# A change to a kernel

A Trainium2 kernel in Tile for eight cores. Each change is traced through the code before it is run; then its result is given, and at the end why.

## The inputs

From the reference program:

~~~python
kernel_name = 'mk_adj_preln_d1_adj_r2_39692c'
_drawn_inputs = setup_float32
def setup_float32(seed: int=0):
    np.random.seed(seed)
    _w = jnp.asarray
    def _rec_inputs():
        import jax
        import jax.numpy as jnp
        _gk = jax.random.key(0)
        x = -0.001547 + 1.001 * jax.random.normal(jax.random.fold_in(_gk, 1), (64, 128, 128), jnp.float32)
        _w = (1.0 + jnp.arange(128, dtype=jnp.float32)) ** (-0.5)
        _w = _w / _w.mean()
        _pij = jnp.clip(0.125 * _w[:, None] * _w[None, :], 0.0, 1.0)
        _a = jax.random.uniform(jax.random.fold_in(_gk, 2), (64, 128, 128)) < _pij
        _a = jnp.logical_or(_a, jnp.swapaxes(_a, -1, -2))
        _a = jnp.logical_or(_a, jnp.eye(128, dtype=bool))
        _af = _a.astype(jnp.float32)
        _af = _af * jax.random.uniform(jax.random.fold_in(_gk, 3), (64, 128, 128), jnp.float32, 0.05, 4.99997)
        adj = _af
        return (x, adj)
    x, adj = _rec_inputs()
    def _L0_gnn_setup():
        import jax, jax.numpy as jnp
        import numpy as np
        B, N, NAB, NF, NG = (8, 128, 128, 128, 64)
        CUTOFF = 5.0
        LN2 = float(np.log(2.0))
        def ssp(x):
            return jax.nn.softplus(x) - LN2
        key = jax.random.key(0)
        ks = jax.random.split(key, 12)
        r = jax.random.normal(ks[0], (B, N, NAB), dtype=jnp.float32)
        e = jax.random.uniform(ks[1], (B, N, N), dtype=jnp.float32) * CUTOFF
        A = (jax.random.uniform(ks[2], (B, N, N)) < 0.3).astype(jnp.float32)
        s = 0.05
        W1 = jax.random.normal(ks[3], (NF, NG), dtype=jnp.float32) * s
        b1 = jnp.zeros((NF,), jnp.float32)
        W2 = jax.random.normal(ks[4], (NF, NF), dtype=jnp.float32) * s
        b2 = jnp.zeros((NF,), jnp.float32)
        Wa = jax.random.normal(ks[5], (NF, NAB), dtype=jnp.float32) * s
        Wd1 = jax.random.normal(ks[6], (NAB, NF), dtype=jnp.float32) * s
        bd1 = jnp.zeros((NAB,), jnp.float32)
        Wd2 = jax.random.normal(ks[7], (NAB, NAB), dtype=jnp.float32) * s
        bd2 = jnp.zeros((NAB,), jnp.float32)
        return {'r': r, 'e': e, 'A': A, 'W1': W1, 'b1': b1, 'W2': W2, 'b2': b2, 'Wa': Wa, 'Wd1': Wd1, 'bd1': bd1, 'Wd2': Wd2, 'bd2': bd2}
    _L0_gnn_all = _L0_gnn_setup()
    _L0_gnn_in = {k: v for k, v in _L0_gnn_all.items() if k in ('W1', 'b1', 'W2', 'b2', 'Wa', 'Wd1', 'bd1', 'Wd2', 'bd2')}
    del _L0_gnn_all
    return {'x': x, 'adj': adj, 'L0_gnn_W1': _L0_gnn_in['W1'], 'L0_gnn_b1': _L0_gnn_in['b1'], 'L0_gnn_W2': _L0_gnn_in['W2'], 'L0_gnn_b2': _L0_gnn_in['b2'], 'L0_gnn_Wa': _L0_gnn_in['Wa'], 'L0_gnn_Wd1': _L0_gnn_in['Wd1'], 'L0_gnn_bd1': _L0_gnn_in['bd1'], 'L0_gnn_Wd2': _L0_gnn_in['Wd2'], 'L0_gnn_bd2': _L0_gnn_in['bd2']}
def setup_float32(seed=0):
    import zlib
    import numpy as np
    out = dict(_drawn_inputs(seed))
    spreads = {'L0_gnn_b1': (0.0, 0.1),
     'L0_gnn_b2': (0.0, 0.1),
     'L0_gnn_bd1': (0.0, 0.346),
     'L0_gnn_bd2': (0.0, 0.1)}
    factors = {}
    for name, (base, spread) in spreads.items():
        noise = np.random.default_rng([zlib.crc32(name.encode()), seed]).standard_normal(out[name].shape)
        drawn = base * np.exp(spread * noise) if base else spread * noise
        out[name] = jnp.asarray(drawn.astype(out[name].dtype))
    for name, factor in factors.items():
        out[name] = (out[name] * factor).astype(out[name].dtype)
    return out
def setup_inputs():
    return {k: jnp.asarray(v).astype(jnp.bfloat16) for k, v in setup_float32(0).items()}
~~~

## The kernel

This version passes the check below.

~~~python
import math
import numpy as np
import ml_dtypes
from concourse import mybir
import concourse.bass as bass
AF = mybir.ActivationFunctionType
OP = mybir.AluOpType
BF = mybir.dt.bfloat16
F32 = mybir.dt.float32
I32 = mybir.dt.int32
NB = 8
LN2 = math.log(2.0)
WIDTH = 5.0 / 63.0
GSCALE = math.sqrt(0.5) / WIDTH
MAGIC = 8388608.0
CH = 7
NG = 5
NS = NG * CH
NV = NG * 128
def input_shard_spec():
    return {
        "x": (("core_a", "core_b", "hbm"), None, None),
        "adj": (("core_a", "core_b", "hbm"), None, None),
    }
def kernel(tc, ins, outs):
    nc = tc.nc
    x, adj = ins["x"], ins["adj"]
    out = outs[0]
    bf = ml_dtypes.bfloat16
    ar = np.arange(128)
    cst_np = np.zeros((128, 128 * 7), np.float32)
    cst_np[:, 0:128] = np.eye(128)
    cst_np[:, 128:256] = (ar[:, None] <= ar[None]) - 256.0 * np.eye(128)
    cst_np[:, 256:384] = ar[:, None] < ar[None]
    cst_np[0, 384:512] = ar
    cst_np[0, 512:768] = -16.0
    cst_np[:, 768:896] = 1.0
    cst_d = nc.inline_tensor(cst_np.astype(bf), name="cst_bf")
    fc_np = np.zeros((128, NV + 8), np.float32)
    fc_np[:, 0:NV] = np.arange(NV)[None]
    fc_np[:, NV : NV + NG] = 16.0 * (7 - 128.0 * np.arange(NG)[None])
    fc_np[:, NV + NG] = -GSCALE * WIDTH * (ar % 64)
    fc_d = nc.inline_tensor(fc_np, name="cst_f32")
    sel_np = np.zeros((NG * 8, NS, 64), np.float32)
    for k in range(NS):
        sel_np[(k // CH) * 8 + k % CH, k, :] = 1.0
    sel_d = nc.inline_tensor(sel_np.reshape(NG * 8, NS * 64).astype(bf), name="cst_sel")
    with (
        tc.sbuf_pool(name="const", bufs=1) as cp,
        tc.sbuf_pool(name="work", bufs=1) as wp,
        tc.sbuf_pool(name="keys", bufs=12) as kp,
        tc.sbuf_pool(name="scat", bufs=36) as sp,
        tc.sbuf_pool(name="hbuf", bufs=3) as hp,
        tc.psum_pool(name="psA", bufs=2) as psA,
        tc.psum_pool(name="psZ", bufs=3) as psZ,
        tc.psum_pool(name="psY", bufs=1) as psY,
    ):
        adjN = cp.tile([128, NB, 128], BF, name="adjN")
        nc.sync.dma_start(out=adjN[:], in_=adj.rearrange("b i j -> i b j"))
        cst = cp.tile([128, 896], BF, name="cst")
        nc.scalar.dma_start(out=cst[:], in_=cst_d[:, :])
        fc = cp.tile([128, NV + 8], F32, name="fc")
        nc.gpsimd.dma_start(out=fc[:], in_=fc_d[:, :])
        xN = cp.tile([128, NB, 128], BF, name="xN")
        nc.sync.dma_start(out=xN[:], in_=x.rearrange("b i j -> i b j"))
        sel = cp.tile([NG * 8, NS * 64], BF, name="sel")
        nc.scalar.dma_start(out=sel[:], in_=sel_d[:, :])
        wraw = cp.tile([128, 5, 128], BF, name="wraw")
        nc.sync.dma_start(out=wraw[:, 0, 0:64], in_=ins["L0_gnn_W1"][:, :])
        nc.sync.dma_start(out=wraw[:, 0, 64:128], in_=ins["L0_gnn_W1"][:, :])
        for n, k in enumerate(("W2", "Wa", "Wd1", "Wd2")):
            nc.gpsimd.dma_start(out=wraw[:, n + 1, :], in_=ins["L0_gnn_" + k][:, :])
        bcol = cp.tile([128, 2], BF, name="bcol")
        for n, k in enumerate(("b1", "bd1")):
            nc.sync.dma_start(out=bcol[:, n : n + 1], in_=ins["L0_gnn_" + k].rearrange("(p o) -> p o", o=1))
        brow = cp.tile([1, 2, 128], BF, name="brow")
        for n, k in enumerate(("b2", "bd2")):
            nc.sync.dma_start(out=brow[:, n, :], in_=ins["L0_gnn_" + k].rearrange("(o f) -> o f", o=1))
        xR = cp.tile([128, 2, 512], BF, name="xR")
        nc.gpsimd.dma_start(
            out=xR[:].rearrange("p g (k e) -> p g k e", k=4),
            in_=x.rearrange("(g b) (i k) e -> (b i) g k e", g=2, k=4),
        )
        ident = cst[:, 0:128]
        Upm = cst[:, 128:256]
        Ust = cst[:, 256:384]
        rowl = cst[:, 384:512]
        rowr = cst[:, 512:768]
        ones = cst[:, 768:896]
        iota = fc[:, 0:NV]
        goff = fc[:, NV : NV + NG]
        offb = fc[:, NV + NG : NV + NG + 1]
        warm = cp.tile([128, 1], BF, name="warm")
        nc.vector.memset(warm[:], 0.0)
        nc.scalar.activation(warm[:], warm[:], AF.Derivative_Erf)
        nz = cp.tile([128, NB, 128], BF, name="nz")
        nc.vector.tensor_scalar(nz[:], adjN[:], 0.0, None, OP.not_equal)
        dg = psZ.tile([128, NB], F32, name="dg", tag="z")
        for b in range(NB):
            nc.tensor.matmul(dg[:, b : b + 1], nz[:, b, :], ones[:, 0:1], start=True, stop=True)
        nch = cp.tile([128, NB], F32, name="nch")
        nchb = cp.tile([128, NB], BF, name="nchb")
        nc.vector.tensor_scalar(nch[:], dg[:], float(CH // 2), 1.0 / CH, OP.add, OP.mult)
        nc.vector.tensor_scalar(nch[:], nch[:], MAGIC, None, OP.add)
        nc.vector.tensor_scalar(nchb[:], nch[:], MAGIC, None, OP.subtract)
        bps = psZ.tile([128, 2, NB], F32, name="bps", tag="z")
        nc.tensor.matmul(bps[:, 0, :], Ust, nchb[:], start=True, stop=True)
        nc.tensor.matmul(bps[:, 1, :], ones, nchb[:], start=True, stop=True)
        nm1 = cp.tile([128, NB], F32, name="nm1")
        nc.vector.tensor_scalar(nm1[:], nchb[:], -1.0, None, OP.add)
        nsq = cp.tile([128, NB], F32, name="nsq")
        nc.vector.tensor_tensor(nsq[:], nchb[:], nchb[:], OP.mult)
        nmid = cp.tile([128, NB], F32, name="nmid")
        nc.vector.scalar_tensor_tensor(nmid[:], bps[:, 0, :], -2.0, nm1[:], OP.mult, OP.subtract)
        b16 = cp.tile([128, NB], F32, name="b16")
        nc.vector.tensor_scalar(b16[:], bps[:, 0, :], 16.0, None, OP.mult)
        rel = cp.tile([128, NB, NG], BF, name="rel")
        nc.vector.tensor_tensor(
            rel[:], b16[:].unsqueeze(2).to_broadcast([128, NB, NG]),
            goff.unsqueeze(1).to_broadcast([128, NB, NG]), OP.add,
        )
        X = [cp.tile([128, 4, 256], BF, name=f"X{gm}") for gm in range(2)]
        Pm = [cp.tile([128, NV], BF, name=f"Pm{b}") for b in range(NB)]
        def columns(gm):
            aT = psA.tile([128, 4, 128], BF, name="aT", tag="mm")
            dc = psA.tile([128, 4, 128], F32, name="dc", tag="mm")
            for b4 in range(4):
                nc.tensor.transpose(aT[:, b4, :], adjN[:, 4 * gm + b4, :], ident)
            nc.scalar.copy(X[gm][:, :, 0:128], aT[:])
            for b4 in range(4):
                nc.tensor.matmul(dc[:, b4, :], nz[:, 4 * gm + b4, :], Upm, start=True, stop=True)
            ch = wp.tile([128, 4, 128], F32, name="ch")
            nc.vector.tensor_scalar(ch[:], dc[:], 1.0 / CH, MAGIC + 52.0, OP.mult, OP.add)
            nc.vector.tensor_scalar(ch[:], ch[:], MAGIC, 9.0, OP.subtract, OP.mult)
            nc.vector.tensor_tensor(X[gm][:, :, 128:256], ch[:], dc[:], OP.add)
        def onehot(b):
            sq = wp.tile([128, NV], BF, name="sq")
            nc.scalar.activation(sq[:], iota, AF.Square, bias=nmid[:, b : b + 1], scale=2.0)
            nc.vector.tensor_scalar(Pm[b][:], sq[:], nsq[:, b : b + 1], None, OP.is_lt)
        kc = [cp.tile([128, 4, NG, 8], F32, name=f"kc{gm}") for gm in range(2)]
        Dm = [[cp.tile([128, 4, 128], BF, name=f"Dm{gm}_{g}") for g in range(NG)] for gm in range(2)]
        A2P = [[cp.tile([128, 4, 128], BF, name=f"A2P{gm}_{g}") for g in range(NG)] for gm in range(2)]
        eT = [cp.tile([NG * 8, 4, 128], BF, name=f"eT{gm}") for gm in range(2)]
        def gather(gm, bp, g):
            pg = psZ.tile([128, 2, 2, 128], F32, name="pg", tag="z")
            pm = [Pm[4 * gm + 2 * bp + bb][:, 128 * g : 128 * g + 128] for bb in range(2)]
            for bb in range(2):
                nc.tensor.matmul(
                    pg[:, :, bb, :], pm[bb], X[gm][:, 2 * bp + bb, :].rearrange("p (k i) -> p k i", k=2),
                    start=bb == 0, stop=False,
                )
            for bb in range(2):
                b = 4 * gm + 2 * bp + bb
                nc.tensor.matmul(
                    pg[:, 1, bb, :], pm[bb], rel[:, b, g : g + 1].to_broadcast([128, 128]), start=False, stop=False
                )
            nc.tensor.matmul(pg[:, 1], rowl, rowr, start=False, stop=True)
            key = kp.tile([128, 2, 128], F32, name="key")
            kv = key[:].rearrange("p b i -> p (b i)").bitcast(BF).rearrange("p (b i t) -> p b i t", b=2, t=2)
            dm = Dm[gm][g][:, 2 * bp : 2 * bp + 2, :]
            nc.vector.tensor_scalar(key[:].bitcast(I32), pg[:, 1].bitcast(I32), -2147483648, None, OP.bitwise_or)
            nc.scalar.copy(kv[:, :, :, 0], pg[:, 0])
            nc.gpsimd.tensor_copy(dm, kv[:, :, :, 1])
            for bb in range(2):
                nc.vector.max(kc[gm][:, 2 * bp + bb, g, :], key[:, bb, :])
            nc.gpsimd.tensor_tensor(A2P[gm][g][:, 2 * bp : 2 * bp + 2, :], kv[:, :, :, 0], kv[:, :, :, 0], OP.mult)
        def etrans(gm):
            pt = psZ.tile([NG * 8, 4, 128], BF, name="pt", tag="z")
            for b4 in range(4):
                ev = kc[gm][:, b4].rearrange("p g s -> p (g s)").bitcast(BF).rearrange("p (s t) -> p s t", t=2)[:, :, 0]
                nc.tensor.transpose(pt[:, b4, :], ev, ident)
            nc.scalar.copy(eT[gm][:], pt[:])
        units = [((0, k), (0, k + 1)) for k in range(0, NS - 1, 2)]
        units += [((0, NS - 1), (1, NS - 1))]
        units += [((1, k), (1, k + 1)) for k in range(0, NS - 1, 2)]
        G = {}
        def gauss(u0, n):
            pa = psA.tile([128, 2, 512], F32, name="pa", tag="mm")
            gt = cp.tile([128, 2, 512], BF, name=f"g{u0}")
            for d in range(n):
                (ga, ka), (gb, kb) = units[u0 + d]
                G[u0 + d] = gt[:, d, :]
                if ga == gb:
                    nc.tensor.matmul(
                        pa[:, d, :], sel[:, 64 * ka : 64 * ka + 128], eT[ga][:].rearrange("p b v -> p (b v)"),
                        start=True, stop=True,
                    )
                else:
                    for h, (gg, kk) in enumerate(units[u0 + d]):
                        nc.tensor.matmul(
                            pa[64 * h : 64 * h + 64, d, :], sel[:, 64 * kk : 64 * kk + 64],
                            eT[gg][:].rearrange("p b v -> p (b v)"), start=True, stop=True, tile_position=(0, 64 * h),
                        )
            nc.scalar.activation(gt[:, 0:n, :], pa[:, 0:n, :], AF.Derivative_Erf, bias=offb, scale=GSCALE)
        S = {}
        def scatter(gm, k, eng):
            g, s = divmod(k, CH)
            st = sp.tile([128, 4, 128], BF, name="S")
            S[gm, k] = st
            nc.vector.tensor_scalar(st[:], Dm[gm][g][:], -1.0 - s, None, OP.is_equal)
            eng.tensor_tensor(st[:], st[:], A2P[gm][g][:], OP.mult)
        mv = cp.tile([128, NB, 2], F32, name="mv")
        sd = cp.tile([128, NB], F32, name="sd")
        vv = cp.tile([128, NB], F32, name="vv")
        def stats():
            for b in range(NB):
                st = wp.tile([128, 6], F32, name="st")
                nc.vector.bn_stats(st[:], xN[:, b, :])
                nc.vector.bn_aggr(mv[:, b, :], st[:])
            nc.vector.tensor_scalar(vv[:], mv[:, :, 1], 1e-5, None, OP.add)
            nc.vector.tensor_scalar(sd[:].bitcast(I32), vv[:].bitcast(I32), 1, None, OP.logical_shift_right)
            nc.vector.tensor_scalar(sd[:].bitcast(I32), sd[:].bitcast(I32), -1.0, float(0x5F3759DF), OP.mult, OP.add)
            for _ in range(4):
                nt = wp.tile([128, NB], F32, name="nt")
                nc.gpsimd.tensor_tensor(nt[:], sd[:], sd[:], OP.mult)
                nc.gpsimd.tensor_tensor(nt[:], nt[:], vv[:], OP.mult)
                nc.gpsimd.tensor_scalar(nt[:], nt[:], -0.5, 1.5, OP.mult, OP.add)
                nc.gpsimd.tensor_tensor(sd[:], sd[:], nt[:], OP.mult)
        columns(0)
        for b in range(4):
            onehot(b)
        stats()
        for bp in range(2):
            for g in range(NG):
                gather(0, bp, g)
        etrans(0)
        bc = cp.tile([128, 2], F32, name="bc")
        nc.gpsimd.tensor_copy(bc[:], bcol[:])
        wT = cp.tile([128, 5, 128], BF, name="wT")
        wps = psZ.tile([128, 5, 128], BF, name="wps", tag="z")
        for n in range(5):
            nc.tensor.transpose(wps[:, n, :], wraw[:, n, :], ident)
        nc.scalar.activation(wT[:, 0, :], wps[:, 0, :], AF.Copy, scale=math.sqrt(math.pi) / 2.0)
        nc.scalar.copy(wT[:, 1:5, :], wps[:, 1:5, :])
        W1p = cp.tile([128, 2, 128], BF, name="W1p")
        nc.gpsimd.memset(W1p[:], 0.0)
        for h in range(2):
            hp64 = slice(64 * h, 64 * h + 64)
            nc.gpsimd.tensor_copy(W1p[hp64, h, :], wT[hp64, 0, :])
        W1T, W2T, WaT, Wd1T, Wd2T = (wT[:, n, :] for n in range(5))
        bpp = psZ.tile([128, 2, 2, 128], F32, name="bpp", tag="z")
        for n, wt in enumerate((W2T, Wd2T)):
            nc.tensor.matmul(bpp[:, 0, n, :], ones, wt, start=True, stop=True)
            nc.tensor.matmul(bpp[:, 1, n, :], ones[0:1, :], brow[0:1, n, :], start=True, stop=True)
        brep = cp.tile([128, 2, 128], F32, name="brep")
        nc.vector.tensor_copy(brep[:], bpp[:, 1])
        nc.vector.scalar_tensor_tensor(brep[:], bpp[:, 0], -LN2, brep[:], OP.mult, OP.add)
        xb = cp.tile([128, 2, 4, 128], F32, name="xb")
        rf = [cp.tile([128, 4, 128], BF, name=f"rf{gm}") for gm in range(2)]
        rfb = [cp.tile([128, 4, 128], BF, name=f"rfb{gm}") for gm in range(2)]
        A2T = [cp.tile([128, 4, 128], BF, name=f"A2T{gm}") for gm in range(2)]
        rfP = [[cp.tile([128, 4, 128], BF, name=f"rfP{gm}_{g}") for g in range(NG)] for gm in range(2)]
        def features(gm):
            bs = slice(4 * gm, 4 * gm + 4)
            xc = wp.tile([128, 4, 128], F32, name="xc")
            nc.gpsimd.tensor_tensor(xc[:], xN[:, bs, :], mv[:, bs, 0:1].to_broadcast([128, 4, 128]), OP.subtract)
            r0 = wp.tile([128, 4, 128], BF, name="r0")
            nc.gpsimd.tensor_tensor(r0[:], xc[:], sd[:, bs].unsqueeze(2).to_broadcast([128, 4, 128]), OP.mult)
            pt = psZ.tile([128, 4, 128], BF, name="ptx", tag="z")
            for b4 in range(4):
                nc.tensor.transpose(pt[:, b4, :], r0[:, b4, :], ident)
            rT = wp.tile([128, 4, 128], BF, name="rT")
            nc.scalar.activation(rT[:], pt[:], AF.Relu)
            prf = psZ.tile([128, 4, 128], F32, name="prf", tag="z")
            for b4 in range(4):
                nc.tensor.matmul(prf[:, b4, :], rT[:, b4, :], WaT, start=True, stop=True)
            nc.scalar.copy(rf[gm][:], prf[:])
            nc.gpsimd.tensor_tensor(
                rfb[gm][:], rf[gm][:], brep[:, 0, :].unsqueeze(1).to_broadcast([128, 4, 128]), OP.mult
            )
            nc.gpsimd.tensor_tensor(A2T[gm][:], X[gm][:, :, 0:128], X[gm][:, :, 0:128], OP.mult)
        def gather_rf(gm, g):
            pf = psZ.tile([128, 4, 128], F32, name="pf", tag="z")
            for b4 in range(4):
                nc.tensor.matmul(
                    pf[:, b4, :], Pm[4 * gm + b4][:, 128 * g : 128 * g + 128], rf[gm][:, b4, :], start=True, stop=True
                )
            nc.scalar.copy(rfP[gm][g][:], pf[:])
        for b in range(4, 8):
            onehot(b)
        columns(1)
        for u in range(0, 16, 2):
            gauss(u, 2)
            if u < 10:
                gather(1, 0, u // 2)
                gather(1, 1, u // 2)
        etrans(1)
        for gm in range(2):
            features(gm)
            for g in range(NG):
                gather_rf(gm, g)
        for u in range(16, 34, 2):
            gauss(u, 2)
        gauss(34, 1)
        for k in range(NS):
            scatter(0, k, nc.gpsimd if k % 3 == 2 else nc.vector)
        scatter(1, NS - 1, nc.gpsimd)
        every = [cp.tile([128, 8, 512], BF, name=f"every{gm}") for gm in range(2)]
        yps = {}
        cnt = {}
        def ybegin(gm):
            y = psY.tile([128, 4, 128], F32, name="yps", tag="y")
            yps[gm] = y
            for b4 in range(4):
                nc.tensor.matmul(y[:, b4, :], rfb[gm][:, b4, :], A2T[gm][:, b4, :], start=b4 == 0, stop=False)
            cnt[gm] = 0
        def w1(u):
            ph = psA.tile([128, 2, 512], F32, name="ph", tag="mm")
            for h in range(2):
                nc.tensor.matmul(ph[:, h, :], W1p[:, h, :], G[u], start=True, stop=True)
            hs = hp.tile([128, 2, 512], BF, name="hs")
            nc.scalar.activation(hs[:], ph[:], AF.Softplus, bias=bc[:, 0:1])
            return hs
        def w2(u, hs):
            res = []
            for h, (gm, k) in enumerate(units[u]):
                z = psZ.tile([128, 4, 128], F32, name="z", tag="z")
                for b4 in range(4):
                    nc.tensor.matmul(z[:, b4, :], hs[:, h, 128 * b4 : 128 * b4 + 128], W2T, start=True, stop=True)
                o = hp.tile([128, 4, 128], BF, name="o", bufs=4)
                nc.vector.tensor_tensor(o[:], z[:], rfP[gm][k // CH][:], OP.mult)
                res.append(o)
            return res
        def yacc(u, os_):
            for h, (gm, k) in enumerate(units[u]):
                if gm not in yps:
                    ybegin(gm)
                cnt[gm] += 1
                for b4 in range(4):
                    nc.tensor.matmul(
                        yps[gm][:, b4, :], os_[h][:, b4, :], S[gm, k][:, b4, :], start=False, stop=cnt[gm] == NS and b4 == 3
                    )
                if cnt[gm] == NS:
                    finish(gm)
        def finish(gm):
            ysb = wp.tile([128, 4, 128], BF, name="ysb")
            nc.vector.tensor_copy(ysb[:], yps[gm][:])
            y1 = psA.tile([128, 4, 128], F32, name="y1", tag="mm")
            nc.tensor.matmul(y1[:], Wd1T, ysb[:], start=True, stop=True)
            s = wp.tile([128, 4, 128], BF, name="s")
            nc.scalar.activation(s[:], y1[:], AF.Softplus, bias=bc[:, 1:2])
            y2 = psA.tile([128, 4, 128], F32, name="y2", tag="mm")
            sv = s[:].rearrange("p b (i k) -> p b i k", k=4)
            for b4 in range(4):
                for k in range(4):
                    nc.tensor.matmul(
                        y2[32 * b4 : 32 * b4 + 32, k, :], sv[:, b4, :, k], Wd2T,
                        start=True, stop=True, tile_position=(0, 32 * b4),
                    )
            mine = cp.tile([128, 4, 128], BF, name=f"mine{gm}")
            nc.vector.tensor_tensor(mine[:], y2[:], xb[:, gm], OP.add)
            with tc.collective(replica_groups=[list(range(8))], shared_outs=[every[gm][:]], sems=1) as cc:
                (recv,) = cc.sems
                cc.remote_dma_broadcast_einops(
                    every[gm][:], mine[:].rearrange("p k e -> p (k e)"), remote_sem=recv, repeat="R p f -> S p R f"
                )
                cc.wait_inc(recv, 16, acquire=[every[gm][:]])
            nc.sync.dma_start(
                out=out.rearrange("(r g b) (i k) e -> g (b i) r (k e)", r=8, g=2, k=4)[gm], in_=every[gm][:]
            )
        for gm in range(2):
            nc.gpsimd.tensor_tensor(
                xb[:, gm], xR[:, gm].rearrange("p (k e) -> p k e", k=4),
                brep[:, 1, :].unsqueeze(1).to_broadcast([128, 4, 128]), OP.add,
            )
        NU = len(units)
        hs = {0: w1(0)}
        os_ = {}
        for u in range(NU):
            if u + 1 < NU:
                hs[u + 1] = w1(u + 1)
            os_[u] = w2(u, hs[u])
            if u >= 1:
                yacc(u - 1, os_[u - 1])
            if u < 17:
                for k in (2 * u, 2 * u + 1):
                    scatter(1, k, nc.gpsimd)
        yacc(NU - 1, os_[NU - 1])
~~~

## The check

Each version is built for the chip and then run in the instruction-level simulator with its race detector on. The run must end, and the outputs must be finite and agree with the reference within bounds. A version can fail by a data race, a semaphore race, a deadlock, NaN or inf, wrong values, a read of memory that it has not written, or a refusal by the build. The simulator fills memory that was never written with NaN and refuses most reads of bytes that still belong to an earlier tile. Tile gives a tile its slot at its first write; tiles of one tag take their slots in the order in which the code first writes them, while other ready work may be reordered; a deadlock over slots is found when the kernel is built.

## Change 1, to the kernel above

~~~diff
--- before.py
+++ after.py
@@ -216,10 +216,19 @@
                 nc.gpsimd.tensor_tensor(nt[:], nt[:], vv[:], OP.mult)
                 nc.gpsimd.tensor_scalar(nt[:], nt[:], -0.5, 1.5, OP.mult, OP.add)
                 nc.gpsimd.tensor_tensor(sd[:], sd[:], nt[:], OP.mult)
+        r0s = {}
+        def normalise(gm):
+            bs = slice(4 * gm, 4 * gm + 4)
+            xc = wp.tile([128, 4, 128], F32, name="xc")
+            nc.gpsimd.tensor_tensor(xc[:], xN[:, bs, :], mv[:, bs, 0:1].to_broadcast([128, 4, 128]), OP.subtract)
+            r0 = r0s[gm] = wp.tile([128, 4, 128], BF, name="r0", bufs=2)
+            nc.gpsimd.tensor_tensor(r0[:], xc[:], sd[:, bs].unsqueeze(2).to_broadcast([128, 4, 128]), OP.mult)
         columns(0)
         for b in range(4):
             onehot(b)
         stats()
+        normalise(0)
+        normalise(1)
         for bp in range(2):
             for g in range(NG):
                 gather(0, bp, g)
@@ -251,11 +260,7 @@
         A2T = [cp.tile([128, 4, 128], BF, name=f"A2T{gm}") for gm in range(2)]
         rfP = [[cp.tile([128, 4, 128], BF, name=f"rfP{gm}_{g}") for g in range(NG)] for gm in range(2)]
         def features(gm):
-            bs = slice(4 * gm, 4 * gm + 4)
-            xc = wp.tile([128, 4, 128], F32, name="xc")
-            nc.gpsimd.tensor_tensor(xc[:], xN[:, bs, :], mv[:, bs, 0:1].to_broadcast([128, 4, 128]), OP.subtract)
-            r0 = wp.tile([128, 4, 128], BF, name="r0")
-            nc.gpsimd.tensor_tensor(r0[:], xc[:], sd[:, bs].unsqueeze(2).to_broadcast([128, 4, 128]), OP.mult)
+            r0 = r0s[gm]
             pt = psZ.tile([128, 4, 128], BF, name="ptx", tag="z")
             for b4 in range(4):
                 nc.tensor.transpose(pt[:, b4, :], r0[:, b4, :], ident)
@@ -276,6 +281,8 @@
                     pf[:, b4, :], Pm[4 * gm + b4][:, 128 * g : 128 * g + 128], rf[gm][:, b4, :], start=True, stop=True
                 )
             nc.scalar.copy(rfP[gm][g][:], pf[:])
+        features(0)
+        features(1)
         for b in range(4, 8):
             onehot(b)
         columns(1)
@@ -286,7 +293,6 @@
                 gather(1, 1, u // 2)
         etrans(1)
         for gm in range(2):
-            features(gm)
             for g in range(NG):
                 gather_rf(gm, g)
         for u in range(16, 34, 2):
~~~

### Trace

1. Hunks in order.
 - Hunk 1 adds `r0s` and `normalise(gm)`: gpsimd ops on `xN`, `mv`, `sd`, writing `xc` (wp, one slot) and `r0` (wp, `bufs=2`). It calls `normalise(0)` and `normalise(1)` after `stats()`, before the first gathers.
 - Hunk 2 removes those lines from `features`, which now takes `r0 = r0s[gm]`.
 - Hunk 3 calls `features(0)` and `features(1)` right after the definition of `gather_rf`, before `onehot(4..7)` and `columns(1)`. They use tag "z" of psZ and write `rT`, `rf`, `rfb`, `A2T`.
 - Hunk 4 drops `features(gm)` from the later loop, leaving only `gather_rf`.

2. Are the inputs of `normalise` written first? `mv` comes from `bn_aggr(mv[:, b, :], st[:])` for b = 0..7, and `sd` from the Newton loop ending in `nc.gpsimd.tensor_tensor(sd[:], sd[:], nt[:], OP.mult)`. Both are inside `stats()`, called one line earlier, and cover all eight columns. `xN` is loaded near the top. Slices 0:4 and 4:8 stay inside NB = 8, so these reads are covered.

3. Slots of `xc` and `r0`. The `xc` of gm = 0 is read by the `r0` write of gm = 0 and by nothing later; the `xc` of gm = 1 takes the one slot after that read. `r0` has two tiles on two slots, each held until the transposes in `features`. Neither tile waits for a third. Growth is one `r0`: 4·128·2 = 1024 bytes per partition. The passing code's total need not be formed for so little. Operands are SBUF only, so gpsimd is allowed them.

4. Does psZ's tag "z" (three slots) jam in the new order? `ptx` is freed by the `AF.Relu` activation into `rT`, `prf` by `nc.scalar.copy(rf[gm][:], prf[:])`. Before them stand `wps`, freed by the two `wT` writes, and `bpp`, freed by the two `brep` ops. No z tile here needs a later z tile in order to be released, and `rT` with one slot is released by the four `prf` matmuls. The order holds no cycle.

5. Other operands of the moved `features`. `ident` is in `cst`. `WaT` is a view of `wT`, filled by `nc.scalar.copy(wT[:, 1:5, :], wps[:, 1:5, :])` above. `brep` is written by `nc.vector.tensor_copy` and the following `scalar_tensor_tensor`, also above. `rf`, `rfb` and `A2T` are allocated just before the definition. One operand remains: `X[gm]` in `nc.gpsimd.tensor_tensor(A2T[gm][:], X[gm][:, :, 0:128], X[gm][:, :, 0:128], OP.mult)`.

6. Who writes `X[0]`? `columns(0)` runs before `stats()` and does `nc.scalar.copy(X[gm][:, :, 0:128], aT[:])` with gm = 0. That precedes `features(0)`, so `A2T[0]` gets the squared transposed adjacency.

7. Who writes `X[1]`? The only writers of `X[gm]` are the scalar copy and the final vector op in `columns(gm)`; for gm = 1 both belong to `columns(1)`. In the new text that call comes after `onehot(4..7)`, which come after `features(1)`. So the A2T line of `features(1)` is traced while `X[1]` has no writer at all. In the old text `features(1)` stood after `columns(1)` and `etrans(1)`.

8. Could the scheduler put the copy first and rescue it? Dependencies are recorded in the order the code writes accesses: a read with an earlier write waits for it, and a write after a read waits for the read. Here the read is first, so `columns(1)`'s copy is at best ordered behind the multiply. `X1` gets its slot at its first write, and at the multiply there has been none. The 4·128 bf16 values read per partition are bytes of a tile never written, NaN in the simulator if it gets that far. No memset on `X` exists anywhere in the code.

9. Hunk 4's remainder: `gather_rf(gm, g)` reads `rf[gm]`, written earlier now, and `Pm[0..7]`, written by the `onehot` calls that precede it. That part is covered. Downstream, `A2T[1]` would feed `ybegin(1)`, so the bad operand is not dead.

10. Weighing: the only fault is certain on every schedule, the read of `X[1][:, :, 0:128]` in `features(1)` ahead of `columns(1)`. Any NaN in `mine1` would only follow from it. The expected first failure is a read of never-written memory.

Verdict before the run: it reads memory that it has not written, or goes out of bounds (chance of passing: 2 in 100).

### Result

The version read memory that it had not written, or went out of bounds.

~~~text
concourse.bass_interp.WorkerFailure: Worker process crashed during simulation: 1 (exit code 1), 2 (exit code 1), 3 (exit code 1), 4 (exit code 1), 5 (exit code 1), 6 (exit code 1), 7 (exit code 1), 8 (exit code 1)
Worker 1 raised RuntimeError: Attempt to read data for sbuf tensor X1_176 (id: 25) accessed memory that's uninitialized
(The other workers' errors are in this exception's `raised`, and on stderr.)
~~~

## Trying a fix

Step 7 found this fault. The message's `X1_176` is `X[1]`, whose only writers are in `columns(1)`; the multiply into `A2T[1]` in `features(1)` stands before that call. All eight workers crash; worker 1's message is the one shown. Only that multiply has to follow `columns(1)`.

~~~diff
--- before.py
+++ after.py
@@ -274,5 +274,4 @@
                 rfb[gm][:], rf[gm][:], brep[:, 0, :].unsqueeze(1).to_broadcast([128, 4, 128]), OP.mult
             )
-            nc.gpsimd.tensor_tensor(A2T[gm][:], X[gm][:, :, 0:128], X[gm][:, :, 0:128], OP.mult)
         def gather_rf(gm, g):
             pf = psZ.tile([128, 4, 128], F32, name="pf", tag="z")
@@ -294,4 +293,5 @@
         etrans(1)
         for gm in range(2):
+            nc.gpsimd.tensor_tensor(A2T[gm][:], X[gm][:, :, 0:128], X[gm][:, :, 0:128], OP.mult)
             for g in range(NG):
                 gather_rf(gm, g)
~~~

Both `X` tiles are complete before the multiplies, and `ybegin` reads `A2T` only later. The remaining inputs of the early `features` calls, `r0s`, `ident`, `WaT` and `brep`, are already written. The patch adds no tile, and the failing version got through the build into simulation, so space and slots are unlikely to fail. The arithmetic is unchanged. A race hidden by the early crash is the small remaining risk. Chance of passing: 95 in 100.

The patched version passed the check.

The run confirms that moving the `A2T` multiply behind `columns(1)` clears the refusal and exposes no second failure; the patched version was not run on a chip. The patch cures the fault. It keeps `normalise` and the rest of `features` early, and gives up only the early place of the `A2T[0]` multiply, whose input `columns(0)` had already written.

## Why change 1 failed

A read that the code places before any write of its tile has no producer to wait for, and the simulator refuses unwritten bytes in a `tensor_tensor` input such as this one. The order of the read and the writes is in the code; the refusal is the check's. Before the change, `features(1)` stood after `columns(1)` and `etrans(1)`, which protected the multiply.

The result on a chip would be wrong (not run): `A2T[1]` would square whatever bytes lay there, and `ybegin(1)` feeds it into the output.

The trace in hindsight. The trace's forecast was right. Step 7 decided it, and step 8 rightly ruled out a rescue by the scheduler. A deadlock over slots is found when the kernel is built, and the failing version got through the build, which agrees with the slot reasoning of steps 3 and 4; the patched version keeps the two `r0` slots and the early `features` calls and passed. The pass also agrees with step 10, which named a single fault.

To carry over. When a helper call is hoisted past other calls, list every tile its whole body reads, for each index it is called with, and find the calls that write the bytes it reads; a trailing side product such as `A2T` can depend on a stage that the main chain does not need.
